# A change to a kernel

A Trainium2 kernel in raw Bass. Each change is traced through the code before it is run; then its result is given, and at the end why.

## The inputs

From the reference program:

~~~python
kernel_name = 'mk_perceiver_d2_seqx_r8_70a827'
~~~

The reference program's inputs, by name, type and shape:

~~~text
x: float32 [16, 32, 512]
ctx_4096: float32 [16, 512, 512]
mask_1x1xSxS2_ff0: float32 [1, 1, 32, 512]
L0_xattn_x1_scale: float32 [1]
L0_xattn_x1_zp: float32 [1]
L0_xattn_x2_scale: float32 [1]
L0_xattn_x2_zp: float32 [1]
L0_attn_scales_q: float32 [4, 4096]
L0_attn_scales_k: float32 [4, 1024]
L0_attn_scales_v: float32 [4, 1024]
L0_attn_scales_o: float32 [32, 512]
L0_attn_qw_q: int32 [512, 4096]
L0_attn_qw_k: int32 [512, 1024]
L0_attn_qw_v: int32 [512, 1024]
L0_attn_qw_o: int32 [4096, 512]
L0_ffn_weight: float32 [512, 512]
L0_ffn_bias: float32 [512]
L0_ffn_gate_w: float32 [8, 512]
L0_ffn_in_channel_scale: float32 [8, 512]
L0_ffn_out_channel_scale: float32 [8, 512]
L1_xattn_Wq: float32 [4096, 512]
L1_xattn_Wk: float32 [1024, 512]
L1_xattn_Wv: float32 [1024, 512]
L1_xattn_Wo: float32 [512, 4096]
L1_xattn_q_norm_w: float32 [128]
L1_xattn_k_norm_w: float32 [128]
L1_attn_Wq: float32 [512, 512]
L1_attn_Wk: float32 [512, 128]
L1_attn_Wv: float32 [512, 128]
L1_attn_Wo: float32 [512, 512]
L1_ffn_gate_qweight: int32 [64, 1376]
L1_ffn_gate_scales: float16 [4, 1376]
L1_ffn_gate_zeros: int32 [4, 172]
L1_ffn_up_qweight: int32 [64, 1376]
L1_ffn_up_scales: float16 [4, 1376]
L1_ffn_up_zeros: int32 [4, 172]
L1_ffn_down_qweight: int32 [172, 512]
L1_ffn_down_scales: float16 [11, 512]
L1_ffn_down_zeros: int32 [11, 64]
~~~

## The kernel

This version passes the check below. Parts that the changes do not touch are left out, as marked.

~~~python
import math
from contextlib import ExitStack
import numpy as np
import concourse.bass as bass
from concourse import mybir
ALU = mybir.AluOpType
ACT = mybir.ActivationFunctionType
AX_X = mybir.AxisListType.X
# ... lines 9 to 14 stand in the diff
TT = N // P
PB = P // S
KC = D // P
CTX = 512
CC = CTX // P
# ... lines 20 to 24 left out
NG = 3 * FB
E = 8
NH, NKV, HD = 32, 8, 128
G = NH // NKV
# ... lines 29 to 35 stand in the diff
PS = 64.0
AREA = 33984
UB = 8
PERIODS = 2 * B
NC = 4
KV_BASE = 16 * B // NC
OUT_AT = (1,4)
FILLS = 7
# ... lines 44 to 49 stand in the diff
NW = NH + 10
BIG = 32768.0
def build(nc, A, out):
    ctx = ExitStack()
    with ctx:
        def sb(name, shape, dt=F32):
            return ctx.enter_context(nc.sbuf_tensor(name, shape, dt))
        def sem(name):
            return ctx.enter_context(nc.semaphore(name))
        bank = [ctx.enter_context(nc.psum_tensor(f"bank{i}", [P, 512], F32)) for i in range(8)]
        x = sb("x", [P, TT, D])
        xn = sb("xn", [P, TT, D])
        xTh = sb("xTh", [P, KC, N], F16)
# ... lines 63 to 73 left out
        sc = sb("sc", [P, 4])
        rc = sb("rc", [P, 2])
# ... lines 76 to 81 left out
        ones16 = sb("ones16", [P, P], F16)
        ones32 = sb("ones32", [P, S])
        cosT = sb("cosT", [P, S])
        sinT = sb("sinT", [P, S])
        causal = sb("causal", [P, S])
        nrm = sb("nrm", [P, 2])
        wqk = sb("wqk", [P, 1])
# ... lines 89 to 101 stand in the diff
            f_out f_outscale f_os f_prod f_bias
             kv_high kv_low wqk_step q_high q_low q_unit q_sq q_sqh q_sql q_ss q_ln q_root q_full qh_done ql_done
            c_high c_low u_done u_high u_low ss_done r_ln r_root qb_copied sc_done sc_mul sc_max sc_nmax sc_exp
            sc_rcp sc_norm p_high p_low pt_turned ox_done ox_high ox_low
# ... lines 106 to 109 left out
        s = {n: sem(n) for n in names}
        s["c_first"] = s["const_ready"]
        s["pool_sin"] = s["const_ready"]
        ctx_loaded = [sem(f"ctx_loaded{i}") for i in range(NC)]
# ... lines 114 to 119 stand in the diff
        wo_base = [16 * NH // 4] * 4 + [0, 0]
# ... lines 121 to 127 stand in the diff
        wh = [view(KC * P, F16).rearrange("p (c n) -> p c n", c=KC) for _ in range(NU)]
        wl = [view(KC * P, F16).rearrange("p (c n) -> p c n", c=KC) for _ in range(NU)]
        rot = [view(N) for _ in range(3)]
        cosx = [view(N) for _ in range(G + 1)]
# ... lines 132 to 143 left out
        owr = [view(D, I32) for _ in range(NO)]
        ows = [view(D) for _ in range(NO)]
        owh = [view(D, F16) for _ in range(NO)]
        owl = [view(D, F16) for _ in range(NO)]
        ffn_start = taken[0]
        taken[0] = 7168
        fbias = view(D)
        fscale = view(2 * D).rearrange("p (a n) -> p a n", a=2)
        taken[0] = AREA - 8192
        raw = [view(KC * P, I32).rearrange("p (c n) -> p c n", c=KC) for _ in range(NU)]
        rsc = [view(KC * P).rearrange("p (c n) -> p c n", c=KC) for _ in range(NU)]
        taken[0] = ffn_start
        fw = view(KC * D).rearrange("p (c n) -> p c n", c=KC)
        fsg = view(KC * D, F16).rearrange("p (c n) -> p c n", c=KC)
# ... lines 158 to 163 left out
        fs16 = view(2 * D, F16).rearrange("p (a n) -> p a n", a=2)
# ... lines 165 to 170 left out
        wkh, wkl, wvh, wvl = [view(KC * NKV * HD, F16).rearrange("p (c n) -> p c n", c=KC) for _ in range(4)]
        taken[0] = 0
        Vh = view(CC * NKV * HD, F16).rearrange("p (c n) -> p c n", c=CC)
        Vl = view(CC * NKV * HD, F16).rearrange("p (c n) -> p c n", c=CC)
        PTh = view(G * CTX, F16).rearrange("p (g c r) -> p g c r", g=G, c=CC)
        PTl = view(G * CTX, F16).rearrange("p (g c r) -> p g c r", g=G, c=CC)
# ... lines 177 to 179 left out
        ch = [view(KC * CTX, F16).rearrange("p (c n) -> p c n", c=KC) for _ in range(2)]
        cl = [view(KC * CTX, F16).rearrange("p (c n) -> p c n", c=KC) for _ in range(2)]
# ... lines 182 to 192 left out
        ksq = [view(CTX) for _ in range(2)]
# ... lines 194 to 199 left out
        graw = view(512, I32)
# ... lines 201 to 216 left out
        wqh = [view(KC * HD, F16).rearrange("p (c n) -> p c n", c=KC) for _ in range(NQ)]
        wql = [view(KC * HD, F16).rearrange("p (c n) -> p c n", c=KC) for _ in range(NQ)]
        kvs = [wqr[2].rearrange("p c n -> p (c n)"), wqr[3].rearrange("p c n -> p (c n)")]
        sqf = [view(N) for _ in range(2)]
        sqh = [view(N, F16) for _ in range(2)]
        sql = [view(N, F16) for _ in range(2)]
        Rq = [view(N) for _ in range(2)]
        qf = [view(N) for _ in range(2)]
# ... lines 225 to 238 left out
        awh, awl = [view(KC * AN, F16).rearrange("p (c n) -> p c n", c=KC) for _ in range(2)]
        aoh, aol = [view(KC * D, F16).rearrange("p (c n) -> p c n", c=KC) for _ in range(2)]
# ... lines 241 to 243 left out
        aph, apl = [view(8 * P, F16).rearrange("p (j n) -> p j n", j=8) for _ in range(2)]
        assert taken[0] == 6144
        vbh, vbl = [view(PB * NKV * 68, F16).rearrange("p (b k n) -> p b k n", b=PB, k=NKV) for _ in range(2)]
        kb2h, kb2l = [view(KC * PB * 64, F16).rearrange("p (c b h s) -> p c b h s", c=KC, b=PB, h=2) for _ in range(2)]
# ... lines 248 to 256 left out
        qrot = view(D)
        kcos = view(P)
        krot = view(P)
        kx = view(D)
# ... lines 261 to 265 left out
        half_q = Qh[:].rearrange("p h b s -> p (h b s)")[:, B * D:]
# ... lines 267 to 274 left out
        ginh = [view(512, F16) for _ in range(2)]
        ginl = [view(512, F16) for _ in range(2)]
        gout = [view(512, F16) for _ in range(TT)]
# ... lines 278 to 290 left out
        EARLY_AT = [(B - 1, 0, 5), (B - 1, 0, 6), (B - 1, 1, 1), (B - 1, 1, 2), (B - 1, 1, 5), (B - 1, 1, 6)]
        def turn_at(r, t):
            return TT * 5 + TURNS.index((r, t)) + 1 if (r, t) in TURNS else TT * r + t + 1
        def norm_at(p, t):
# ... lines 295 to 306 stand in the diff
                n = g * G + u if u < G else g
                return src[u][:, bass.ds(n, 1), :], scl[u][bass.ds(n, 1), :]
            def load_block(u, g, first):
                r = u
                if not first:
                    sp.wait_ge(s["w_low"], g * NU + u - NU + 1)
                wsrc, ssrc = wblock(u, g)
                sp.dma_start(raw[r].rearrange("p c n -> p (c n)").rearrange("p (o n) -> p o n", o=1), wsrc).then_inc(raw_loaded[r], 16)
# ... lines 315 to 321 stand in the diff
            for g in range(1, NKV):
                for u in range(NU):
                    load_block(u, g, False)
            def load_ow(r, h, wait):
                if wait is not None:
                    sp.wait_ge(s["ow_low"], wait)
                sp.dma_start(owr[r].rearrange("p (o n) -> p o n", o=1), A["qw_o"][:, bass.ds(h, 1), :]).then_inc(ow_loaded[r], 16)
                sp.dma_start(ows[r].rearrange("p (o n) -> p o n", o=1), A["scales_o"][bass.ds(h, 1), :].partition_broadcast(P)).then_inc(ow_loaded[r], 16)
            def load_kv(a, W, n, wait):
                if wait is not None:
                    sp.wait_ge(s["kv_low"], wait)
                sp.dma_start(kvs[a].rearrange("p (o n) -> p o n", o=1), A[W][:, bass.ds(n, 1), :]).then_inc(kv_loaded[a], 16)
# ... lines 334 to 348 left out
            sp.dma_start(fw, A["f_weight"]).then_inc(s["f_loaded"], 16)
            sp.dma_start(fgw, A["f_gate"]).then_inc(s["f_loaded"], 16)
            for r in range(0, KR, 32):
                sp.dma_start(fscale[r:r + E, 0, :], A["f_in"]).then_inc(s["f_loaded"], 16)
                sp.dma_start(fscale[r:r + E, 1, :], A["f_outs"]).then_inc(s["f_loaded"], 16)
            sp.dma_start(fbias, A["f_bias"].partition_broadcast(P)).then_inc(s["f_loaded"], 16)
            sp.dma_start(nrm[:, 0:1], A["q_norm_w"]).then_inc(s["f_loaded"], 16)
            sp.dma_start(nrm[:, 1:2], A["k_norm_w"]).then_inc(s["f_loaded"], 16)
            def load_wq(r, h, wait):
                if wait is not None:
                    sp.wait_ge(s["q_low"], wait)
                sp.dma_start(wqr[r].rearrange("p c n -> p (c n)").rearrange("p (o n) -> p o n", o=1), A["Wq"][:, bass.ds(h, 1), :]).then_inc(wq_loaded[r], 16)
# ... lines 361 to 365 left out
            sp.wait_ge(s["x_ready"], 3 * TT)
            for g in range(G):
                sp.dma_start(maskx[g * S:(g + 1) * S, :], A["mask"]).then_inc(s["f_loaded"], 16)
            for dst, n in ((fifteen, "g_fifteen"), (shp, "g_shp"), (sh8, "g_sh8"), (gzp[0:NG, :], "g_z")):
                sp.dma_start(dst, A[n]).then_inc(s["f_loaded"], 16)
            sp.wait_ge(s["transposed"], 5 * TT)
            sp.dma_start(ctxf[:].rearrange("p c n -> p (c n)").rearrange("p (o n) -> p o n", o=1), A["ctxT"][bass.ds(0, 1)].rearrange("b p n -> p b n")).then_inc(c_loaded, 16)
# ... lines 373 to 375 left out
            def load_ctx(b):
                sp.wait_ge(s["c_low"], b)
                sp.dma_start(ctxf[:].rearrange("p c n -> p (c n)").rearrange("p (o n) -> p o n", o=1), A["ctxT"][bass.ds(b, 1)].rearrange("b p n -> p b n")).then_inc(c_loaded, 16)
# ... lines 379 to 387 left out
            def load_wo(n):
# ... lines 389 to 393 left out
                if n < NH:
                    src = A["Wo"][:, n:n + 1, :]
                elif n < NH + 6:
                    src = A["aw"][:, n - NH:n - NH + 1, :]
# ... lines 398 to 400 left out
            def load_packed(m):
                one = lambda v: v.rearrange("p (o n) -> p o n", o=1)
                if m > 0:
                    sp.wait_ge(s["w_low"], NKV * NU + 1 + m)
                    sp.dma_start(A["g_pairs"][:, m - 1:m, :], one(gpair)).then_inc(g_stored, 16)
                if m < NG:
                    sp.dma_start(one(graw), A["g_q"][:, m:m + 1, :]).then_inc(raw_loaded[0], 16)
                    sp.dma_start(one(gs16), A["g_s"][m:m + 1, :].partition_broadcast(P)).then_inc(raw_loaded[0], 16)
                    sp.dma_start(one(gz16), A["g_zrows"][m:m + 1, :].partition_broadcast(P)).then_inc(raw_loaded[0], 16)
            sp.wait_ge(s["g_zc"], 1)
            sp.dma_start(A["g_zrows"], gzc[0:NG, :]).then_inc(gz_stored, 16)
# ... lines 412 to 446 left out
            for dst, n in ((acos, "a_cos"), (asin, "a_sin"), (amask, "a_mask"), (acaus, "a_caus"), (adiag, "a_diag"), (arep.rearrange("p b n -> p (b n)"), "a_rep")):
                sp.dma_start(dst, A[n]).then_inc(s["f_loaded"], 16)
# ... lines 449 to 452 left out
            for m in range(NG):
                if m >= NR:
                    sp.wait_ge(s["g_used"], m - NR + 1)
                sp.dma_start(gring[m % NR].rearrange("p (o n) -> p o n", o=1), A["g_pairs"][:, m:m + 1, :]).then_inc(gring_loaded[m % NR], 16)
            for t in range(TT):
                sp.wait_ge(s["x_ready"], 5 * TT + t + 1)
# ... lines 459 to 483 left out
        def transpose_tile(pe, r, ready, base, step, t):
# ... lines 485 to 490 left out
            for c in range(KC):
                mm = nc.tensor.transpose(bank[t % 2][:, c * P:(c + 1) * P], xn[:, t, c * P:(c + 1) * P], ident[:])
            mm.then_inc(s["transposed"], 1)
        def transposes(pe, r, ready, base, step=1):
            for t in range(TT):
                transpose_tile(pe, r, ready, base, step, t)
# ... lines 497 to 503 left out
            nc.tensor.matmul(ps, lh, rh, start=first, stop=False)
            nc.tensor.matmul(ps, lh, rl, start=False, stop=False)
            return nc.tensor.matmul(ps, ll, rh, start=False, stop=last)
# ... lines 507 to 513 stand in the diff
                pe.wait_ge(s["ctx_coded"], b + 1)
                if t >= 2 and i == 0:
# ... lines 516 to 523 stand in the diff
            def after(g, n):
                return not isinstance(g, int) or g >= n
            def unit(u, g):
                n = g * NU + u
# ... lines 528 to 537 left out
                if u < G + 1:
                    for c in range(KC):
                        mm = split3(ps[:], wh[u][:, c, :], wl[u][:, c, :], xTh[:, c, :], xTl[:, c, :], c == 0, c == KC - 1)
                else:
                    for t in range(TT):
                        o = ps[:, t * HD:(t + 1) * HD]
                        tok = slice(t * P, (t + 1) * P)
                        for c in range(KC):
                            mm = split3(o, xTh[:, c, tok], xTl[:, c, tok], wh[u][:, c, :], wl[u][:, c, :], c == 0, c == KC - 1)
# ... lines 547 to 831 left out
            def out_project(t):
# ... lines 833 to 835 left out
                for c in range(KC):
                    mm = split3(bank[3][:], xTh[:, c, tok], xTl[:, c, tok], aoh[:, c, :], aol[:, c, :], c == 0, c == KC - 1)
# ... lines 838 to 892 left out
            def gstep(m, i, o, kind, f):
                pe.wait_ge(gring_loaded[m % NR], USED + 16 * (m // NR + 1))
                h, lo = gring[m % NR][:, 0:512], gring[m % NR][:, 512:1024]
                if kind != "down":
# ... lines 897 to 899 left out
                    for c in range(KC):
                        w = slice(c * P, (c + 1) * P)
                        mm = split3(bank[k][:], h[:, w], lo[:, w], xTh[:, c, :], xTl[:, c, :], c == 0, c == KC - 1)
# ... lines 903 to 908 left out
                        if last:
                            mm.then_inc(s["g_last"], 1)
                if m < NG - 1:
                    mm.then_inc(s["g_used"], 1)
# ... lines 913 to 919 stand in the diff
            ve.wait_ge(s["ln_aggr"], n)
            ve.tensor_scalar(vare[:, t:t + 1], mv[:, t, 1:2], EPS, 1.0, ALU.add, ALU.mult).then_inc(s["ln_var"], 1)
        def norm_out(ve, p, t):
            ve.wait_ge(s["ln_rstd"], norm_at(p, t))
            ve.tensor_scalar(xn[:, t, :], x[:, t, :], mv[:, t, 0:1], rstd[:, t:t + 1], ALU.subtract, ALU.mult).then_inc(s["ln_out"], 1)
# ... lines 925 to 933 left out
        def split_low_tile(ve, r, t):
            ve.wait_ge(s["xt_high"], TT * r + t + 1)
            tok = slice(t * P, (t + 1) * P)
            ve.tensor_tensor(xTl[:, :, tok], bview(t % 2, KC, P), xTh[:, :, tok], ALU.subtract).then_inc(s["xt_low"], 1)
# ... lines 938 to 941 left out
        def _(ve):
            ve.memset(neghalf[:], -0.5).then_inc(s["const_ready"], 1)
            ve.memset(ones16[:], 1.0).then_inc(s["const_ready"], 1)
            ve.memset(ones32[:], 1.0 / HD).then_inc(s["const_ready"], 1)
            ve.memset(onesm[:], 1.0 / HD).then_inc(s["const_ready"], 1)
            ve.memset(epst[:], EPS).then_inc(s["const_ready"], 1)
            ve.wait_ge(s["scal_loaded"], 64)
            ve.reciprocal(rc[:], sc[:, 0:2]).then_inc(s["scal_done"], 1)
            ve.tensor_scalar(zp[:], sc[:, 2:4], MID, 1.0, ALU.subtract, ALU.mult).then_inc(s["scal_done"], 1)
            ve.tensor_scalar(nz[:], sc[:, 2:4], -1.0, MID, ALU.mult, ALU.add).then_inc(s["scal_done"], 1)
            ve.tensor_tensor(s12[:], sc[:, 0:1], sc[:, 1:2], ALU.mult).then_inc(s["scal_done"], 1)
            ve.wait_ge(s["scal_done"], 4)
            ve.tensor_scalar(kz1[:], zp[:, 0:1], float(D), 0.0, ALU.mult, ALU.add).then_inc(s["scal_done"], 1)
            for t in range(TT):
                norm_stats(ve, 0, t)
            for t in range(TT):
# ... lines 958 to 971 stand in the diff
            def after(g, n):
                return not isinstance(g, int) or g >= n
            def weight(u, g):
                n = g * NU + u
                ve.wait_ge(s["w_scale"], n + 1)
                ve.scalar_tensor_tensor(out=rsc[u], in0=raw[u], scalar=8.0, in1=rsc[u], op0=ALU.subtract, op1=ALU.mult).then_inc(s["w_full"], 1)
            def tile_update(t):
                ve.wait_ge(s["ctx_used"], PB * (t + 1))
                ve.tensor_scalar(acc, bank[4 + t % 2][:], nz[:, 0:1], corr[:, t:t + 1], ALU.mult, ALU.add).then_inc(s["l0x_step"], 1)
                ve.wait_ge(s["l0x_step"], 2 * t + 1)
                ve.tensor_tensor(acc, bank[2 + t % 2][:], acc, ALU.add).then_inc(s["l0x_step"], 1)
                ve.wait_ge(s["l0x_step"], 2 * t + 2)
                ve.scalar_tensor_tensor(out=x[:, t, :], in0=acc, scalar=s12[:, 0:1], in1=x[:, t, :], op0=ALU.mult, op1=ALU.add).then_inc(s["x_ready"], 1)
                norm_stats(ve, 1, t)
                if t >= 1:
# ... lines 987 to 997 stand in the diff
                    tile_update(b // PB - 1)
            tile_update(TT - 1)
            norm_out(ve, 1, TT - 1)
            ve.wait_ge(s["const_loaded"], 48)
# ... lines 1002 to 1004 left out
            def rope(u, g):
# ... lines 1006 to 1010 left out
                ve.tensor_tensor(cosx[u].rearrange("p (b s) -> p b s", b=B), ps, tb(cosT), ALU.mult).then_inc(s["cos_done"], 1)
                if u not in POOL_SIN:
                    r = rot[u % 3].rearrange("p (b s) -> p b s", b=B)
                    ve.tensor_tensor(r, r, tb(sinT), ALU.mult).then_inc(s["sin_done"], 1)
            def rope_low(u, g):
# ... lines 1016 to 1018 left out
                if u < G:
                    ve.tensor_tensor(qgl[:, :, u, :], r3, qgh[:, :, u, :], ALU.subtract).then_inc(s["rl_done"], 1)
                else:
                    ve.tensor_tensor(kl, cosx[u], kh, ALU.subtract).then_inc(s["rl_done"], 1)
            def value_low(g):
                ve.wait_ge(s["v_high"], g + 1)
                ve.scalar_tensor_tensor(out=vl, in0=bview(unit_b[(NU - 1) % 3], TT, HD), scalar=1.0 / WS, in1=vh, op0=ALU.mult, op1=ALU.subtract).then_inc(s["v_low"], 1)
            def softmax_a(g):
# ... lines 1027 to 1029 left out
                ve.tensor_tensor(sm, bview(S_B, B, S), causal[:].rearrange("p (o s) -> p o s", o=1).to_broadcast([P, B, S]), ALU.add).then_inc(s["s_masked"], 1)
# ... lines 1031 to 1033 left out
                ve.tensor_tensor(sm, sm, smx.rearrange("p (b o) -> p b o", o=1).to_broadcast([P, B, S]), ALU.subtract).then_inc(s["s_sub"], 1)
            def softmax_b(g):
                ve.wait_ge(s["s_exp"], g + 1)
                ve.tensor_reduce(smr, sm, AX_X, ALU.add).then_inc(s["s_sum"], 1)
# ... lines 1038 to 1041 left out
            def turn_low(g):
                ve.wait_ge(s["t_high"], g + 1)
                ve.scalar_tensor_tensor(out=ptl, in0=bview(T_B, TT, P), scalar=PS, in1=pth, op0=ALU.mult, op1=ALU.subtract).then_inc(s["t_low"], 1)
            def out_low(g, i0, i1):
                for i in range(i0, i1):
# ... lines 1047 to 1050 left out
                    ve.tensor_tensor(qw, o, qv, ALU.subtract).then_inc(s["o_low"], 1)
# ... lines 1052 to 1079 left out
            def ow_full(r, ho):
                ve.wait_ge(ow_loaded[r], ho * 32 + 32)
                ve.scalar_tensor_tensor(out=ows[r], in0=owr[r], scalar=8.0, in1=ows[r], op0=ALU.subtract, op1=ALU.mult).then_inc(s["ow_full"], 1)
            def ow_low(r, ho):
                ve.wait_ge(s["ow_high"], ho * NO + r + 1)
                ve.scalar_tensor_tensor(out=owl[r], in0=ows[r], scalar=WS, in1=owh[r], op0=ALU.mult, op1=ALU.subtract).then_inc(s["ow_low"], 1)
# ... lines 1086 to 1100 left out
            def kv_low(a, lo, hi, n, ho):
                ve.wait_ge(s["kv_high"], ho * 2 + a + 1)
                blk = bass.ds(n * HD, HD)
                ve.scalar_tensor_tensor(out=lo[:, :, blk], in0=wqr[2 + a], scalar=WS, in1=hi[:, :, blk], op0=ALU.mult, op1=ALU.subtract).then_inc(s["kv_low"], 1)
# ... lines 1105 to 1118 left out
            def l0_update(t):
                ve.wait_ge(s["oproj_done"], NH - TT + t + 1)
                ve.scalar_tensor_tensor(out=x[:, t, :], in0=bank[ACC[t]][:], scalar=1.0 / (WS * PS), in1=x[:, t, :], op0=ALU.mult, op1=ALU.add).then_inc(s["x_ready"], 1)
# ... lines 1122 to 1125 left out
            ve.scalar_tensor_tensor(out=fgl, in0=fgw, scalar=WS, in1=fgh, op0=ALU.mult, op1=ALU.subtract).then_inc(s["w_low"], 1)
# ... lines 1127 to 1129 left out
            ve.scalar_tensor_tensor(out=fs16[low], in0=fscale[low], scalar=FSC, in1=fs16[low], op0=ALU.mult, op1=ALU.subtract).then_inc(s["f_fill"], 1)
            ve.wait_ge(s["f_logits"], 1)
            ve.tensor_scalar(rt, bview(2, 16, E)[:, 0:TT, :], 1.0 / WS, 0.0, ALU.mult, ALU.add).then_inc(s["f_raw"], 1)
# ... lines 1133 to 1136 left out
            ve.tensor_tensor(rt, rt, over(rmx), ALU.subtract).then_inc(s["s_sub"], 1)
            ve.wait_ge(s["s_exp"], NKV + 1)
            ve.tensor_reduce(rsm, rt, AX_X, ALU.add).then_inc(s["s_sum"], 1)
# ... lines 1140 to 1144 left out
            ve.tensor_scalar(rt16, rt, RS, 0.0, ALU.mult, ALU.add).then_inc(s["f_fill"], 1)
            ve.wait_ge(s["f_fill"], 4)
            ve.scalar_tensor_tensor(out=rt3[:, :, 32:32 + E], in0=rt, scalar=RS, in1=rt16, op0=ALU.mult, op1=ALU.subtract).then_inc(s["f_fill"], 1)
# ... lines 1148 to 1152 left out
            for t in range(TT):
                ve.wait_ge(s["f_inscale"], t + 1)
                ve.scalar_tensor_tensor(out=xn[:, t, :], in0=bank[4 + t][:], scalar=1.0 / (RS * FSC), in1=xn[:, t, :], op0=ALU.mult, op1=ALU.mult).then_inc(s["f_y"], 1)
            for t in range(2):
                ve.tensor_tensor(x[:, t, :], x[:, t, :], fbias, ALU.add).then_inc(s["f_bias"], 1)
            split_low(ve, 3)
            for t in range(2, TT):
                ve.tensor_tensor(x[:, t, :], x[:, t, :], fbias, ALU.add).then_inc(s["f_bias"], 1)
            def ffn_update(t):
# ... lines 1162 to 1166 left out
                ve.tensor_tensor(x[:, t, :], x[:, t, :], fos[t % 2], ALU.add).then_inc(s["x_ready"], 1)
# ... lines 1168 to 1171 left out
            ve.tensor_scalar(wqk[:], wqk[:], HD ** -0.5 * QS / WS, 0.0, ALU.mult, ALU.add).then_inc(s["wqk_step"], 1)
            ve.wait_ge(s["wqk_step"], 2)
            def qstep(n, r, weight, full):
                if weight:
                    r2 = (r + 2) % NQ
                    ve.wait_ge(s["q_high"], n + 3)
                    ve.scalar_tensor_tensor(out=wql[r2], in0=wqr[r2], scalar=WS, in1=wqh[r2], op0=ALU.mult, op1=ALU.subtract).then_inc(s["q_low"], 1)
# ... lines 1179 to 1190 left out
            for hq in range(1, NH // NQ - 1):
# ... lines 1192 to 1197 left out
                if hq == 5:
                    ve.wait_ge(s["g_znib"], 2)
                    ve.tensor_scalar(gzc[0:NG], gzx[0:NG], 1.0, WS, ALU.add, ALU.mult).then_inc(s["g_zc"], 1)
# ... lines 1201 to 1223 left out
            def out_low4(e, b, hh):
                ve.wait_ge(s["ox_high"], e + 1)
                hs = slice(hh * 16, hh * 16 + 16)
                ve.tensor_tensor(Ql[:, hs, bass.ds(b, 1), :].rearrange("p h o s -> p h (o s)"), bank[7][:].rearrange("p (h s) -> p h s", h=16), Qh[:, hs, bass.ds(b, 1), :].rearrange("p h o s -> p h (o s)"), ALU.subtract).then_inc(s["ox_low"], 1)
            def soft(e, i):
# ... lines 1229 to 1232 left out
                def masked(g):
                    ve.tensor_tensor_reduce(out=tmp[:, g, :], in0=tmp[:, g, :], in1=maskx, scale=1.0, scalar=-3.0e38, op0=ALU.add, op1=ALU.max, accum_out=smaxx[:, g:g + 1]).then_inc(s["sc_max"], 1)
                def negated(g):
                    ve.tensor_scalar(nmaxx[:, g:g + 1], smaxx[:, g:g + 1], -1.0, 0.0, ALU.mult, ALU.add).then_inc(s["sc_nmax"], 1)
# ... lines 1237 to 1250 left out
            def weights_of(e, i):
# ... lines 1252 to 1255 left out
                ve.tensor_scalar(rpsx[:, pair], rinvx[:, pair], PS, 0.0, ALU.mult, ALU.add).then_inc(s["sc_norm"], 1)
            def probs_low(e, i):
                for g in (2 * i, 2 * i + 1):
                    ve.wait_ge(s["p_high"], e * G + g + 1)
                    ve.scalar_tensor_tensor(out=Pl[:, g, :], in0=tmp[:, g, :], scalar=rpsx[:, g:g + 1], in1=Ph[:, g, :], op0=ALU.mult, op1=ALU.subtract).then_inc(s["p_low"], 1)
            def wo_low(n):
                ve.wait_ge(s["ow_high"], NH + n + 1)
                ve.scalar_tensor_tensor(out=wol[n], in0=wor[raw_slot(n)], scalar=WS, in1=woh[n], op0=ALU.mult, op1=ALU.subtract).then_inc(s["ow_low"], 1)
# ... lines 1264 to 1312 left out
            def xattn_update(t):
                ve.wait_ge(s["oproj_done"], NH + t + 1)
                ve.scalar_tensor_tensor(out=x[:, t, :], in0=bank[ACX[t]][:], scalar=1.0 / (WS * PS), in1=x[:, t, :], op0=ALU.mult, op1=ALU.add).then_inc(s["x_ready"], 1)
                norm_stats(ve, 4, t)
            def turned_low(r, t):
                ve.wait_ge(s["xt_high"], turn_at(r, t))
                tok = slice(t * P, (t + 1) * P)
                ve.tensor_tensor(xTl[:, :, tok], bview(TURN_B[r, t], KC, P), xTh[:, :, tok], ALU.subtract).then_inc(s["xt_low"], 1)
            def keys_rope(t):
# ... lines 1322 to 1333 left out
                ve.scalar_tensor_tensor(out=avl, in0=bank[6][:, P:2 * P], scalar=1.0 / WS, in1=avh, op0=ALU.mult, op1=ALU.subtract).then_inc(s["v_low"], 1)
            def queries_rope(t):
# ... lines 1336 to 1339 left out
                ve.tensor_tensor(xn[:, t, :].rearrange("p (h i) -> p h i", h=NH), ps.rearrange("p (h i) -> p h i", h=NH), lane(acos, NH, AH), ALU.mult).then_inc(s["ar_cos"], 1)
# ... lines 1341 to 1348 left out
            def soft_of(t):
                ve.wait_ge(s["s_done"], NKV + t + 1)
                for r in range(PB):
# ... lines 1352 to 1357 left out
                    ve.tensor_tensor(to, ps.rearrange("p (c h) s -> p c h s", c=KC), mx.rearrange("p (c h o) -> p c h o", c=KC, o=1).to_broadcast([P, KC, 2, S]), ALU.subtract).then_inc(s["s_sub"], 1)
            def turned_probs_low(t):
                for half in range(2):
                    ve.wait_ge(s["t_high"], NKV + 2 * t + half + 1)
                    ve.scalar_tensor_tensor(out=apl[:, half * 4:half * 4 + 4, :].rearrange("p j n -> p (j n)"), in0=bank[(7, 0)[half]][:], scalar=PS, in1=aph[:, half * 4:half * 4 + 4, :].rearrange("p j n -> p (j n)"), op0=ALU.mult, op1=ALU.subtract).then_inc(s["t_low"], 1)
            def outs_norm(t):
                for half in range(2):
# ... lines 1365 to 1370 left out
                    mm = ve.tensor_tensor(xn[:, t, :].rearrange("p (k a n) -> p k a n", k=4, a=2)[:, :, half, :].rearrange("p k (g d) -> p k g d", g=G), ps[:, :, 0:64].rearrange("p k (g d) -> p k g d", g=G),
                                          rv.rearrange("p k (g o) -> p k g o", o=1).to_broadcast([P, 4, G, AH]), ALU.mult)
                mm.then_inc(s["ao_full"], 1)
            def attn_update(t):
                ve.wait_ge(s["ao_proj"], t + 1)
                ve.scalar_tensor_tensor(out=x[:, t, :], in0=bank[3][:], scalar=1.0 / WS, in1=x[:, t, :], op0=ALU.mult, op1=ALU.add).then_inc(s["x_ready"], 1)
# ... lines 1377 to 1409 left out
            def gstep(m, i, o, kind, f):
# ... lines 1411 to 1427 left out
                if inner is not None:
                    ve.wait_ge(s["g_inh"], inner + 1)
                    par = 0 if isinstance(m, int) and m == 2 else parity(o)
                    ve.tensor_tensor(ginl[par], gint, ginh[par], ALU.subtract).then_inc(s["g_inl"], 1)
            blocks(ve, gstep)
            for t in range(TT):
                ve.wait_ge(s["g_half"], t + 1)
                ve.tensor_tensor(x[:, t, :], x[:, t, :], gout[t], ALU.add).then_inc(s["x_ready"], 1)
        def split_high(act, r):
            for t in range(TT):
                act.wait_ge(s["transposed"], TT * r + t + 1)
# ... lines 1439 to 1446 stand in the diff
                act.wait_ge(raw_loaded[u], g * 32 + 32)
                nc.scalar.activation(rsc[u], rsc[u], ACT.Copy, scale=WS).then_inc(s["w_scale"], 1)
            def weight_high(u, g):
                act.wait_ge(s["w_full"], g * NU + u + 1)
                if after(g, 1):
                    act.wait_ge(s["unit_done"], g * NU + u + 1 - NU)
                nc.scalar.activation(wh[u], rsc[u], ACT.Copy).then_inc(s["w_high"], 1)
            for b in range(B):
# ... lines 1455 to 1461 stand in the diff
                weight_high(u, 0)
            split_high(act, 1)
            def rotate(u, g):
                act.wait_ge(s["unit_done"], g * NU + u + 1)
# ... lines 1466 to 1480 left out
            def value_high(g):
# ... lines 1482 to 1484 left out
                nc.scalar.activation(vh, bview(unit_b[(NU - 1) % 3], TT, HD), ACT.Copy, scale=1.0 / WS).then_inc(s["v_high"], 1)
# ... lines 1486 to 1488 left out
            def turn_high(g):
# ... lines 1490 to 1492 left out
                nc.scalar.activation(pth, bview(T_B, TT, P), ACT.Copy, scale=PS).then_inc(s["t_high"], 1)
# ... lines 1494 to 1529 left out
            def ow_split(r, ho, first):
# ... lines 1531 to 1533 left out
                nc.scalar.activation(owh[r], ows[r], ACT.Copy, scale=WS).then_inc(s["ow_high"], 1)
# ... lines 1535 to 1544 left out
            def kv_split(a, ho, hi, b0):
                act.wait_ge(kv_loaded[a], ho * 16 + 16 + KV_BASE)
                nc.scalar.activation(hi[:, :, bass.ds((ho * 2 + a - b0) * HD, HD)], wqr[2 + a], ACT.Copy, scale=WS).then_inc(s["kv_high"], 1)
# ... lines 1548 to 1561 left out
            for r in range(0, KR, 32):
                nc.scalar.activation(fs16[r:r + E], fscale[r:r + E], ACT.Copy, scale=FSC).then_inc(s["f_sign"], 1)
            nc.scalar.activation(fgh, fgw, ACT.Copy, scale=WS).then_inc(s["w_high"], 1)
# ... lines 1565 to 1568 left out
            for t in range(TT):
                act.wait_ge(s["f_outscale"], t + 1)
                if t >= 2:
                    act.wait_ge(s["x_ready"], 2 * TT + t - 1)
                nc.scalar.activation(fos[t % 2], bank[2 + t % 2][:], ACT.Copy, scale=1.0 / (RS * FSC)).then_inc(s["f_os"], 1)
            split_high(act, 4)
            def qstep(n, r, weight, unit, norm):
                if weight:
# ... lines 1577 to 1580 left out
                    nc.scalar.activation(wqh[r2], wqr[r2], ACT.Copy, scale=WS).then_inc(s["q_high"], 1)
                if unit:
# ... lines 1583 to 1585 left out
                    nc.scalar.activation(sqf[r % 2], bank[r][:], ACT.Square, scale=1.0 / WS).then_inc(s["q_sq"], 1)
# ... lines 1587 to 1590 left out
                if norm:
# ... lines 1592 to 1595 left out
                    nc.scalar.activation(Rq[rp], bank[4 + rp][:], ACT.Ln, bias=epst[:, 0:1]).then_inc(s["q_ln"], 1)
                    act.wait_ge(s["q_ln"], n)
                    nc.scalar.activation(Rq[rp], Rq[rp], ACT.Exp, scale=-0.5).then_inc(s["q_root"], 1)
# ... lines 1599 to 1615 left out
            def unit_high(b, hh, u):
# ... lines 1617 to 1620 left out
                if u < G:
# ... lines 1622 to 1628 left out
                    nc.scalar.activation(ksqh[:, u, :], ps[:], ACT.Square, scale=1.0 / WS).then_inc(s["q_sqh"], 1)
                    nc.scalar.activation(ksq[u % 2], ps[:], ACT.Square, scale=1.0 / WS).then_inc(s["q_sq"], 1)
                    nc.scalar.activation(Kh[:, hh, u, :], ps[:], ACT.Copy, scale=1.0 / WS).then_inc(s["u_high"], 1)
                else:
                    if u == G and (not isinstance(b, int) or e >= 2):
                        act.wait_ge(s["ox_done"], e - 1)
                    nc.scalar.activation(Vh[:, u - G, hh * 512:hh * 512 + 512], ps[:], ACT.Copy, scale=1.0 / WS).then_inc(s["u_high"], 1)
# ... lines 1636 to 1639 left out
            def key_norm(e):
# ... lines 1641 to 1643 left out
                nc.scalar.activation(R, bank[2][:], ACT.Ln, bias=epst[:, 0:1]).then_inc(s["r_ln"], 1)
                act.wait_ge(s["r_ln"], e + 1)
                nc.scalar.activation(R, R, ACT.Exp, scale=-0.5).then_inc(s["r_root"], 1)
            def exps4(e, i):
                for g in (2 * i, 2 * i + 1):
                    act.wait_ge(s["sc_nmax"], e * G + g + 1)
                    nc.scalar.activation(tmp[:, g, :], tmp[:, g, :], ACT.Exp, bias=nmaxx[:, g:g + 1], accum_out=sumx[:, g:g + 1]).then_inc(s["sc_exp"], 1)
            def probs_high(e, i):
# ... lines 1652 to 1654 left out
                for g in (2 * i, 2 * i + 1):
                    nc.scalar.activation(Ph[:, g, :], tmp[:, g, :], ACT.Copy, scale=rpsx[:, g:g + 1]).then_inc(s["p_high"], 1)
# ... lines 1657 to 1663 left out
            def wo_high(n):
                act.wait_ge(wo_loaded[raw_slot(n)], wo_base[raw_slot(n)] + 16 * raw_uses(n))
                nc.scalar.activation(woh[n], wor[raw_slot(n)], ACT.Copy, scale=WS).then_inc(s["ow_high"], 1)
# ... lines 1667 to 1791 left out
        def _(pool):
# ... lines 1793 to 1898 left out
def tables():
# ... lines 1900 to 1906 left out
    causal = np.where(np.arange(S)[None, :] <= q[:, None], 0.0, -1e30).astype(np.float32)
# ... lines 1908 to 1928 left out
def kernel(**inputs):
# ... lines 1930 to 1935 left out
    for n in ("q", "k", "v"):
        named["qw_" + n] = column_blocks(inputs["L0_attn_qw_" + n])
        sc = np.asarray(inputs["L0_attn_scales_" + n])
# ... lines 1939 to 1978 left out
    arrays, A = {}, {}
    for n, a in named.items():
        a = np.ascontiguousarray(a)
        arrays["in_" + n] = a
        A[n] = nc.dram_tensor("in_" + n, a.shape, mybir.dt.from_np(a.dtype), kind="ExternalInput").ap()
    A["g_pairs"] = nc.dram_tensor("g_pairs", (P, NG, 1024), F16, kind="Internal").ap()
    A["g_zrows"] = nc.dram_tensor("g_zrows", (NG, 512), F16, kind="Internal").ap()
# ... lines 1986 to 1989 left out
~~~

## The check

Each version is built for the chip and then run in the instruction-level simulator with its race detector on. The run must end, and the outputs must be finite and agree with the reference within bounds. A version can fail by a data race, a semaphore race, a deadlock, NaN or inf, wrong values, a read of memory that it has not written, or a refusal by the build. The simulator fills memory that was never written with NaN and refuses most reads of bytes that still belong to an earlier tile.

## Change 1, to the kernel above

~~~diff
--- before.py
+++ after.py
@@ -9,6 +9,7 @@
 F32 = mybir.dt.float32
 F16 = mybir.dt.float16
 I32 = mybir.dt.int32
+U8 = mybir.dt.uint8
 P = 128
 B, S, D = 16, 32, 512
 N = B * S
@@ -29,7 +30,6 @@
 AN = D + 2 * NKV * AH
 HALF = HD // 2
 EPS = 1e-5
-ROUND = 1.5 * 2.0 ** 23
 MID = 128.0
 WS = 64.0
 QS = 64.0
@@ -44,6 +44,9 @@
 CONSTS = 5
 POOL_SIN = (1, 3)
 LEAD = 3
+NCU = 8
+NCQ = 4
+FIRST = 4
 NR = 6
 NA = 10
 EARLY = 6
@@ -89,13 +92,13 @@
         area = sb("area", [P, AREA], F32)
         taken = [0]
         def view(size, dt=F32):
-            words = size if dt in (F32, I32) else size // 2
+            words = size if dt in (F32, I32) else size // 4 if dt == U8 else size // 2
             v = area[:, taken[0]:taken[0] + words]
             taken[0] += words
             return v if dt == F32 else v.bitcast(dt)
-        names = """x_loaded scal_loaded const_loaded ident_zero ident_ready const_ready
+        names = """scal_loaded const_loaded ident_zero ident_ready const_ready
             scal_done ln_stats ln_aggr ln_var ln_rstd ln_out xq_step transposed xt_high xt_low x_ready
-            ctx_scaled ctx_clipped ctx_coded ctx_used l0x_step
+            ctx_scaled ctx_coded ctx_used l0x_step
             w_scale w_full w_high w_low unit_done rot_done cos_done sin_done rope_done rh_done rl_done
             v_high v_low s_done s_masked s_max s_sub s_exp s_sum s_rcp s_norm t_done t_high t_low pv_done o_high o_low
             f_loaded f_sign   f_logits f_raw       f_turned f_rT f_inscale f_y
@@ -114,6 +117,7 @@
         raw_loaded = [sem(f"raw_loaded{i}") for i in range(6)]
         wq_loaded = [sem(f"wq_loaded{i}") for i in range(4)]
         c_loaded = sem("c_loaded")
+        x_loaded = [sem(f"x_loaded{i}") for i in range(TT)]
         ow_loaded = [sem(f"ow_loaded{i}") for i in range(4)]
         kv_loaded = ctx_loaded[2:4]
         wo_loaded = wq_loaded + [sem(f"wo_loaded{i}") for i in (4, 5)]
@@ -121,7 +125,9 @@
         block = ctx.enter_context(nc.Block())
         taken[0] = 8 * KC * P // 2 * 2
         cf = [view(CC * D).rearrange("p (c d) -> p c d", c=CC) for _ in range(NC)]
-        cq = [view(CC * D, F16).rearrange("p (c d) -> p c d", c=CC) for _ in range(2)]
+        cu = [view(CC * D, U8).rearrange("p (c d) -> p c d", c=CC) for _ in range(NCU)]
+        cq = [view(CC * D, F16).rearrange("p (c d) -> p c d", c=CC) for _ in range(NCQ)]
+        xu = view(TT * D, U8).rearrange("p (t d) -> p t d", t=TT)
         acc = view(D)
         taken[0] = 0
         NU = G + 2
@@ -295,12 +301,8 @@
             return TT * 4 + NORMS.index((p, t)) + 1 if p >= 4 else TT * p + t + 1
         @block.sync
         def _(sp):
-            for i, n in enumerate(["x1_scale", "x2_scale", "x1_zp", "x2_zp"]):
-                sp.dma_start(sc[:, i:i + 1], A["L0_xattn_" + n].rearrange("(a o) -> a o", a=1).partition_broadcast(P)).then_inc(s["scal_loaded"], 16)
-            sp.dma_start(x[:], A["x"].rearrange("b s d -> (b s) d").rearrange("(t p) d -> p t d", p=P)).then_inc(s["x_loaded"], 16)
-            sp.dma_start(cosT[:], A["rope_cos"]).then_inc(s["const_loaded"], 16)
-            sp.dma_start(sinT[:], A["rope_sin"]).then_inc(s["const_loaded"], 16)
-            sp.dma_start(causal[:], A["causal"]).then_inc(s["const_loaded"], 16)
+            for t in range(TT):
+                sp.dma_start(x[:, t, :], A["x"].rearrange("b s d -> (b s) d")[t * P:(t + 1) * P]).then_inc(x_loaded[t], 16)
             def wblock(u, g):
                 src = [A["qw_q"]] * G + [A["qw_k"], A["qw_v"]]
                 scl = [A["scales_q"]] * G + [A["scales_k"], A["scales_v"]]
@@ -315,7 +317,7 @@
                 sp.dma_start(rsc[r].rearrange("p c n -> p (c n)").rearrange("p (o n) -> p o n", o=1), ssrc.partition_broadcast(P)).then_inc(raw_loaded[r], 16)
             for b in range(B):
                 if b >= NC:
-                    sp.wait_ge(s["ctx_coded"], b - NC + 1)
+                    sp.wait_ge(s["ctx_scaled"], b - NC + 1)
                 sp.dma_start(cf[b % NC], A["ctx_4096"][b].rearrange("(c p) d -> p c d", p=P)).then_inc(ctx_loaded[b % NC], 16)
                 if B - 2 * NU <= b and (b - B) % 2 == 0:
                     load_block((b - B + 2 * NU) // 2, 0, True)
@@ -507,7 +509,7 @@
         @block.tensor
         def _(pe):
             pe.wait_ge(s["ident_ready"], 1)
-            transposes(pe, 0, "xq_step", 0, 4)
+            transposes(pe, 0, "xq_step", 0, 3)
             pe.wait_ge(s["xt_high"], TT)
             for b in range(B):
                 t, i = b // PB, b % PB
@@ -516,8 +518,8 @@
                     pe.wait_ge(s["x_ready"], t - 1)
                 pa, pb = bank[2 + t % 2], bank[4 + t % 2]
                 for c in range(CC):
-                    nc.tensor.matmul(pa[S * i:S * i + S, :], xTh[:, c, b * S:(b + 1) * S], cq[b % 2][:, c, :], start=(c == 0), stop=(c == CC - 1))
-                    mm = nc.tensor.matmul(pb[S * i:S * i + S, :], ones16[:, 0:S], cq[b % 2][:, c, :], start=(c == 0), stop=(c == CC - 1))
+                    nc.tensor.matmul(pa[S * i:S * i + S, :], xTh[:, c, b * S:(b + 1) * S], cq[b % NCQ][:, c, :], start=(c == 0), stop=(c == CC - 1))
+                    mm = nc.tensor.matmul(pb[S * i:S * i + S, :], ones16[:, 0:S], cq[b % NCQ][:, c, :], start=(c == 0), stop=(c == CC - 1))
                 mm.then_inc(s["ctx_used"], 1)
             transposes(pe, 1, "ln_out", TT)
             pe.wait_ge(s["xt_low"], TT)
@@ -913,7 +915,7 @@
             blocks(pe, gstep)
         def norm_stats(ve, p, t):
             n = norm_at(p, t)
-            ve.wait_ge(s["x_ready"], n - TT) if p else ve.wait_ge(s["x_loaded"], 16)
+            ve.wait_ge(s["x_ready"], n - TT) if p else ve.wait_ge(x_loaded[t], 16)
             ve.bn_stats(stats[:, t, :], x[:, t, :]).then_inc(s["ln_stats"], 1)
             ve.wait_ge(s["ln_stats"], n)
             ve.bn_aggr(mv[:, t, :], stats[:, t, :]).then_inc(s["ln_aggr"], 1)
@@ -958,14 +960,12 @@
                 norm_out(ve, 0, t)
             ve.wait_ge(s["ln_out"], TT)
             for t in range(TT):
-                ve.tensor_scalar(xn[:, t, :], xn[:, t, :], rc[:, 0:1], sc[:, 2:3], ALU.mult, ALU.add).then_inc(s["xq_step"], 1)
-                ve.wait_ge(s["xq_step"], 4 * t + 1)
-                ve.tensor_scalar(xn[:, t, :], xn[:, t, :], 255.0, 0.0, ALU.min, ALU.max).then_inc(s["xq_step"], 1)
-                ve.wait_ge(s["xq_step"], 4 * t + 2)
-                ve.tensor_scalar(xn[:, t, :], xn[:, t, :], ROUND, ROUND + MID, ALU.add, ALU.subtract).then_inc(s["xq_step"], 1)
-                ve.wait_ge(s["xq_step"], 4 * t + 3)
+                ve.tensor_scalar(xu[:, t, :], xn[:, t, :], rc[:, 0:1], sc[:, 2:3], ALU.mult, ALU.add).then_inc(s["xq_step"], 1)
+                ve.wait_ge(s["xq_step"], 3 * t + 1)
+                ve.tensor_scalar(xn[:, t, :], xu[:, t, :], MID, 1.0, ALU.subtract, ALU.mult).then_inc(s["xq_step"], 1)
+                ve.wait_ge(s["xq_step"], 3 * t + 2)
                 ve.reduce_sum(rowsum[:, t:t + 1], xn[:, t, :], AX_X).then_inc(s["xq_step"], 1)
-            ve.wait_ge(s["xq_step"], 4 * TT)
+            ve.wait_ge(s["xq_step"], 3 * TT)
             ve.wait_ge(s["scal_done"], 5)
             ve.tensor_scalar(corr[:], rowsum[:], kz1[:, 0:1], nz[:, 1:2], ALU.subtract, ALU.mult).then_inc(s["scal_done"], 1)
             ve.wait_ge(s["scal_done"], 6)
@@ -987,11 +987,9 @@
                     norm_out(ve, 1, t - 1)
             for b in range(B):
                 ve.wait_ge(s["ctx_scaled"], b + 1)
-                ve.tensor_scalar(cf[b % NC], cf[b % NC], 255.0, 0.0, ALU.min, ALU.max).then_inc(s["ctx_clipped"], 1)
-                ve.wait_ge(s["ctx_clipped"], b + 1)
-                if b >= 2:
-                    ve.wait_ge(s["ctx_used"], b - 1)
-                ve.tensor_scalar(cq[b % 2], cf[b % NC], ROUND, ROUND + MID, ALU.add, ALU.subtract).then_inc(s["ctx_coded"], 1)
+                if b >= NCQ:
+                    ve.wait_ge(s["ctx_used"], b - NCQ + 1)
+                ve.tensor_scalar(cq[b % NCQ], cu[b % NCU], MID, 1.0, ALU.subtract, ALU.mult).then_inc(s["ctx_coded"], 1)
                 if b >= B - LEAD:
                     weight(b - B + LEAD, 0)
                 if b % PB == 0 and b:
@@ -1439,8 +1437,12 @@
                 nc.scalar.activation(xTh[:, :, t * P:(t + 1) * P], bview(t % 2, KC, P), ACT.Copy).then_inc(s["xt_high"], 1)
         @block.scalar
         def _(act):
+            for i, n in enumerate(["x1_scale", "x2_scale", "x1_zp", "x2_zp"]):
+                act.dma_start(sc[:, i:i + 1], A["L0_xattn_" + n].rearrange("(a o) -> a o", a=1).partition_broadcast(P)).then_inc(s["scal_loaded"], 16)
             act.preload_act_table_set("natural_log_exp_and_others")
-            split_high(act, 0)
+            act.dma_start(cosT[:], A["rope_cos"]).then_inc(s["const_loaded"], 16)
+            act.dma_start(sinT[:], A["rope_sin"]).then_inc(s["const_loaded"], 16)
+            act.dma_start(causal[:], A["causal"]).then_inc(s["const_loaded"], 16)
             def after(g, n):
                 return not isinstance(g, int) or g >= n
             def weight_scale(u, g):
@@ -1455,7 +1457,11 @@
                 if b == 0:
                     act.wait_ge(s["scal_done"], 1)
                 act.wait_ge(ctx_loaded[b % NC], 16 * (b // NC + 1))
-                nc.scalar.activation(cf[b % NC], cf[b % NC], ACT.Identity, bias=sc[:, 3:4], scale=rc[:, 1:2]).then_inc(s["ctx_scaled"], 1)
+                if b >= NCU:
+                    act.wait_ge(s["ctx_coded"], b - NCU + 1)
+                nc.scalar.activation(cu[b % NCU], cf[b % NC], ACT.Identity, bias=sc[:, 3:4], scale=rc[:, 1:2]).then_inc(s["ctx_scaled"], 1)
+                if b == FIRST - 1:
+                    split_high(act, 0)
                 if b >= B - LEAD - 1:
                     weight_scale(b - B + LEAD + 1, 0)
             for u in range(LEAD - 1):
~~~

### Trace

1. Hunks in order.
 - `U8` is added and `ROUND` removed; `NCU = 8`, `NCQ = 4`, `FIRST = 4` are new.
 - `view` gains a U8 word size. Names `x_loaded` and `ctx_clipped` go, and a list `x_loaded[0..TT-1]` comes.
 - `cu` (8 slots) and `xu` are new area views; `cq` grows from 2 to 4 slots.
 - On sync, x is loaded per tile, and the scalar and constant DMAs leave; the `cf` refill now waits on `ctx_scaled`.
 - On TensorE, the first transposes use step 3, and `cq` is indexed modulo `NCQ`.
 - On VectorE, quantising x takes 3 instructions per tile through `xu`; the context takes one, from `cu` to `cq`.
 - On ScalarE, seven DMAs are issued at the start, the affine writes `cu`, and `split_high(act, 0)` moves to after b = 3.

2. Area layout. TT = 512/128 = 4, KC = 4, CC = 4, PB = 4, G = 4, NU = 6. `taken` starts at 4096 words. `cf` takes 4 x 2048, to 12288. A `cu` slot is 2048/4 = 512 words, so eight end at 16384. `cq` takes 4 x 1024, to 20480. `xu` takes 512, to 20992, and `acc` 512, to 21504. The old end was 14848. Is anything in the new 14848..21504 range live early? `raw` and `rsc`, which are loaded during the context loop, start at AREA - 8192 = 25792 and run to 31936, so they are clear. `wh` and `wl` take 0..3072, also clear. `rot` and `cosx` reach 7168, over `cf`, as they did before.

3. Later views over the range (`ows`, `owh` and `owl` among them) need an order after the context phase. `load_ow` stands on sync behind `load_block(u, g, False)`, which waits `w_low >= g*NU+u-NU+1`, up to 42. A `unit_done` comes only after TensorE's `transposes(pe, 1, "ln_out", TT)`, which needs all norms and thereby `x_ready` and `ctx_used` = 16. Every read of `cu`, `cq`, `xu` and `acc` precedes that chain. Pool's code is left out, so an early Pool write there cannot be judged.

4. The view expression parses as `size if ... else (size // 4 if U8 else size // 2)`. A 512-word slice bitcast to U8 gives 2048 elements, which fits "(c d)" with c = 4 and "(t d)" with t = 4.

5. `cf` ring. Sync at b = 4 waits `ctx_scaled >= 1`, so ScalarE has read slot 0. Does VectorE still read `cf`? The new line reads `cu[b % NCU]` only, so the weaker wait is sufficient. At b = 15 it waits 12, and slot 3's user b = 11 is done. ScalarE waits `ctx_loaded[b % NC]` for 16*(b//4+1). Two loads on one slot's semaphore never overlap, since the second follows the first's activation. The total of 64 matches `KV_BASE` = 64.

6. `cu` ring. ScalarE at b = 8 waits `ctx_coded >= 1`, so VectorE has finished reading slot 0; at b = 15 it waits 8, for b = 7. VectorE waits `ctx_scaled >= b+1` before reading. `cq` ring: VectorE at b = 4 waits `ctx_used >= 1`, and at b = 15 it waits 12, slot 3's last user being b = 11. TensorE waits `ctx_coded >= b+1`. The increment sits on the last matmul, and the Trainium skill's TensorE page states that matmuls complete in program order.

7. Deadlock question: ScalarE now does b = 0..3 before `split_high(act, 0)`. Those trips need `scal_done >= 1` and the first four loads, which have no wait. `scal_done` needs `scal_loaded >= 64`, and the four DMAs are issued first on ScalarE's own queue. No `ctx_coded` wait occurs before b = 8. `split_high` needs `transposed`, which needs `xq_step`, hence the VectorE prologue. That needs `ln_rstd`; its producer is left out. The old scalar body began with `split_high(act, 0)`, so the printed ScalarE stream produced no rstd ahead of it either.

8. Onward: TensorE needs `xt_high` = 4 before b = 0. VectorE codes b = 0..3 without waits; at b = 4 it needs `ctx_used` 1, and TensorE is then free to run. After coding b = 4 it runs `tile_update(0)`, needing `ctx_used` 4, and all of those are coded. TensorE at b = 8 waits `x_ready >= 1`, given by that update; at b = 12 it waits 2, given at VectorE b = 8 by `tile_update(1)`, whose `ctx_used` 8 TensorE has by then. ScalarE at b = 12 issues `weight_scale(0)`, and VectorE reaches `weight(0)` at b = 13. ScalarE at b = 13 needs `ctx_coded` 6 only. The raw block is loaded from sync's b = 4 on, behind `ctx_scaled` waits that depend on no weight. No cycle appears.

9. `xq_step` now counts three per tile: affine waited by 3t+1, recentre by 3t+2, `reduce_sum` ends 3t+3; t = 0 gives 1, 2, 3 and t = 3 gives 10, 11, 12, with `3 * TT` = 12. TensorE's step of 3 agrees. The waits between dependent VectorE instructions are kept, which the Trainium skill's VectorE page demands for a same-engine read after write. The recentre overwrites `xn` only after the affine has read it. `xu` is fully written per tile before it is read.

10. x loads: `x_loaded[t]` gets 16 from one DMA, and `norm_stats(ve, 0, t)` waits for 16. `norm_out` follows through `ln_rstd`. No use of `s["x_loaded"]` or `ctx_clipped` remains in the printed lines; left-out ones cannot be checked. Semaphores grow by two. The printed name rows hold about 97, the printed lists about 25, and four rows are hidden.

11. The ScalarE-issued DMAs are plain copies, which the Trainium skill's DMA page allows from that queue. `sc` is read by ScalarE as bias, and VectorE's wait for all 64 followed by `scal_done` orders that read. `cosT`, `sinT` and `causal` still raise `const_loaded` to 48, which VectorE waits for.

12. PSUM: `split_high(0)` reads banks 0 and 1, and TensorE's context matmuls write banks 2 to 5 only after `xt_high` = 4. The move leaves no new pair on one bank. `xTh` is not rewritten until round 1 transposes, behind the context matmuls.

13. Values. The old path clipped to 0..255 and rounded to nearest even by the magic constant, then subtracted 128. The new path relies on the fp32 to uint8 output conversion of VectorE and ScalarE to do both. Would truncation or wrapping occur? The Trainium skill does not say how that conversion rounds or saturates. Should it truncate, codes shift by half a step on average; should it wrap, an outlier becomes grossly wrong. With nearest-even and saturation the codes are identical. The rest is exact: u8 minus 128 fits fp16, and `corr` uses the same `rowsum`. This stays the one open value question, and nothing printed shows it failing.

14. Weighing: rings, counts and layout close by their lines. The riskiest new access is ScalarE's write to `cu[b % NCU]`, closed by `act.wait_ge(s["ctx_coded"], b - NCU + 1)`. The remaining risk is the uint8 conversion, which would show as wrong values, then hidden users of the area or of removed names. The forecast is a pass.

Verdict before the run: it passes the check (chance of passing: 80 in 100).

### Result

The version passed the check. It also gave the right result on a Trainium2 chip.

## Why change 1 passed

A near version failed with a semaphore race:

~~~text
SemaphoreRace: DVE (I-13772) waits for semaphore $100 x_loaded >= 16, which can be met by SP (I-52) (incremented it to 16) and also by SP (I-55) (incremented it to 64): on hardware the wait may pass after either.
~~~

From that version to this one:

~~~diff
--- before.py
+++ after.py
@@ -97,5 +97,5 @@
             taken[0] += words
             return v if dt == F32 else v.bitcast(dt)
-        names = """x_loaded scal_loaded const_loaded ident_zero ident_ready const_ready
+        names = """scal_loaded const_loaded ident_zero ident_ready const_ready
             scal_done ln_stats ln_aggr ln_var ln_rstd ln_out xq_step transposed xt_high xt_low x_ready
             ctx_scaled ctx_coded ctx_used l0x_step
@@ -118,4 +118,5 @@
         wq_loaded = [sem(f"wq_loaded{i}") for i in range(4)]
         c_loaded = sem("c_loaded")
+        x_loaded = [sem(f"x_loaded{i}") for i in range(TT)]
         ow_loaded = [sem(f"ow_loaded{i}") for i in range(4)]
         kv_loaded = ctx_loaded[2:4]
@@ -302,5 +303,5 @@
         def _(sp):
             for t in range(TT):
-                sp.dma_start(x[:, t, :], A["x"].rearrange("b s d -> (b s) d")[t * P:(t + 1) * P]).then_inc(s["x_loaded"], 16)
+                sp.dma_start(x[:, t, :], A["x"].rearrange("b s d -> (b s) d")[t * P:(t + 1) * P]).then_inc(x_loaded[t], 16)
             def wblock(u, g):
                 src = [A["qw_q"]] * G + [A["qw_k"], A["qw_v"]]
@@ -915,5 +916,5 @@
         def norm_stats(ve, p, t):
             n = norm_at(p, t)
-            ve.wait_ge(s["x_ready"], n - TT) if p else ve.wait_ge(s["x_loaded"], 16 * t + 16)
+            ve.wait_ge(s["x_ready"], n - TT) if p else ve.wait_ge(x_loaded[t], 16)
             ve.bn_stats(stats[:, t, :], x[:, t, :]).then_inc(s["ln_stats"], 1)
             ve.wait_ge(s["ln_stats"], n)
~~~

The place most easily broken is the x load, now split into `TT` = 4 DMAs. Each goes to its own semaphore, `.then_inc(x_loaded[t], 16)`, and `norm_stats` waits `ve.wait_ge(x_loaded[t], 16)`. Only one DMA can raise that semaphore, so 16 means tile t has landed.

The near version sent all four to `s["x_loaded"]` and waited `16 * t + 16`. Its message says the wait for 16 can be met by I-52 (to 16) and by I-55 (to 64), likely the loads of t = 0 and t = 3. The Trainium skill's DMA page gives the same rule for the chip: a DMA's 16 increments come from engines that finish independently, and two DMAs in flight on one semaphore can fill the count before the earlier one has landed. It asks for one semaphore per in-flight slot. No chip run of the near version is shown, so a stale tile there is not observed.

The rings hold as well: `cf` is refilled after `ctx_scaled`, `cu` is rewritten after `ctx_coded >= b - NCU + 1`, and `cq` after `ctx_used >= b - NCQ + 1`. `if b == FIRST - 1:` keeps `split_high(act, 0)` ahead of the first `ctx_coded` wait at b = 8.

The trace in hindsight. The forecast was right. Step 10 closed the near version's fault: "`x_loaded[t]` gets 16 from one DMA". Steps 5 to 8 closed the rings and the start order.

Step 8 is false in "VectorE codes b = 0..3 without waits": each trip waits `ctx_scaled >= b + 1`, that is 1 to 4. Step 6 states that wait, and ScalarE supplies it before `split_high(act, 0)`, so the conclusion stands.

Step 13 left uint8 rounding and saturation open; the check and the chip run settle that the values agree within bounds for these inputs, not the conversion rule itself. Steps 3, 7 and 10 rested partly on left-out lines (Pool's writes, the producer of `ln_rstd`, hidden names); the passing run shows no fault there.

To carry over. When one load is split into several DMAs in flight together, check that each partial wait has a semaphore that no other DMA in flight with its own raises; a cumulative count on a semaphore they share does not say which DMA has landed.
